# A change to a kernel

A Trainium2 kernel in Tile. Each change is traced through the code before it is run; then its result is given, and at the end why.

## The inputs

The reference program's inputs, by name, type and shape:

~~~text
L0_attn_x: float32 [2, 1024, 128]
L0_attn_Wq: float32 [128, 128]
L0_attn_Wk: float32 [128, 128]
L0_attn_Wv: float32 [128, 128]
L0_attn_Wo: float32 [128, 128]
L0_attn_W_down_kv: float32 [128, 32]
L0_attn_W_up_k: float32 [32, 128]
L0_attn_W_up_v: float32 [32, 128]
L0_ffn_router_w: float32 [160, 128]
L0_ffn_expert_bias: float32 [160]
L0_ffn_w_gate: float32 [160, 64, 128]
L0_ffn_w_down: float32 [160, 128, 64]
L0_ffn_w_gate_shared: float32 [64, 128]
L0_ffn_w_down_shared: float32 [128, 64]
L1_attn_M_init: float32 [128, 128]
L1_attn_eta_w: float32 [128]
L1_attn_eta_b: float32 [1]
L1_attn_alpha_w: float32 [128]
L1_attn_alpha_b: float32 [1]
L1_attn_gate_w: float32 [128]
L1_attn_gate_b: float32 [1]
L1_attn_vg_w1: float32 [128, 128]
L1_attn_vg_w2: float32 [128, 128]
L1_ffn_gate_w: float32 [8, 128]
L1_ffn_w13_weight: float32 [8, 512, 128]
L1_ffn_w2_weight: float32 [8, 128, 256]
~~~

## The kernel

This version passes the check below. Parts that the changes do not touch are left out, as marked.

~~~python
from contextlib import ExitStack
import concourse.bass as bass
import concourse.tile as tile
from concourse import mybir
from concourse.masks import make_identity
from concourse._compat import with_exitstack
F32 = mybir.dt.float32
I32 = mybir.dt.int32
BF16 = mybir.dt.bfloat16
AF = mybir.ActivationFunctionType
ALU = mybir.AluOpType
AX = mybir.AxisListType
PSUM = bass.MemoryType.PSUM
P = 128
B, S = 2, 1024
T = B * S
NT = T // P
NB = T // 512
NH, HD, DL = 16, 8, 32
NG = NH // 4
KT = S // P
CLAMP = 10000.0
DECAY = 0.01 * 0.01
# ... lines 24 to 31 stand in the diff
ONE = 32 * P * PAGES
ROUND = 1.5 * 2.0**23
CH = 64
NCH = S // CH
NE1, INTER1 = 8, 256
EPS = 1e-05
LIMIT = 2000.0
def attention_general(tc, small, xnT, wq_sb, wk_sb, wv_sb, wdn_sb, wuk_sb, wuv_sb, wo_sb,
                      ident, x_sb, ln_stats):
    nc = tc.nc
    with tc.tile_pool(name="gaw", bufs=1) as aw, tc.tile_pool(name="ga2", bufs=2) as a2, \
            tc.tile_pool(name="gps_s", bufs=2, space=PSUM) as ps_s, \
            tc.tile_pool(name="gps_t", bufs=2, space=PSUM) as ps_t, \
            tc.tile_pool(name="gps_o", bufs=1, space=PSUM) as ps_o, \
            tc.tile_pool(name="gps_m", bufs=1, space=PSUM) as ps_m:
        NF = 2 * S - P
        dec = aw.tile([P, NF], F32, tag="dec", name="dec")
        nc.gpsimd.iota(dec, pattern=[[-1, NF]], base=S - P, channel_multiplier=1,
                       allow_small_or_imprecise_dtypes=True)
        nc.scalar.activation(dec, dec, AF.Abs)
        nc.scalar.activation(dec, dec, AF.Exp, scale=-DECAY)
        for b in range(B):
            qT = aw.tile([P, NG, S], F32, tag="qT", name=f"qT_{b}")
            kT = aw.tile([P, NG, S], F32, tag="kT", name=f"kT_{b}")
            vv = aw.tile([P, KT, NG * P], F32, tag="vv", name=f"vv_{b}")
            for blk in range(2):
                cols = slice(b * S + blk * 512, b * S + (blk + 1) * 512)
                own = slice(blk * 512, (blk + 1) * 512)
                for g in range(NG):
                    pq = ps_t.tile([P, 512], F32, tag="t", name="pq")
                    nc.tensor.matmul(pq, wq_sb[:, g, :], xnT[:, cols], start=True, stop=True)
                    nc.scalar.mul(qT[:, g, own], pq, SCALE)
                pkv = ps_m.tile([P, 512], F32, tag="m", name="pkv")
                nc.tensor.matmul(pkv, wk_sb, xnT[:, cols], start=True, stop=False)
                nc.tensor.matmul(pkv, wv_sb, xnT[:, cols], start=False, stop=True)
# ... lines 67 to 72 left out
                for g in range(NG):
                    pk = ps_t.tile([P, 512], F32, tag="t", name="pk")
                    nc.tensor.matmul(pk, wuk_sb[:, g, :], latT, start=True, stop=True)
                    nc.vector.tensor_copy(kT[:, g, own], pk)
# ... lines 77 to 80 left out
            def scores(qt, h, rs):
                g, j = divmod(h, 4)
                rows = slice(32 * j, 32 * j + 32)
# ... lines 84 to 92 left out
                nc.vector.tensor_tensor_reduce(e, e, dec[:, off : off + S], 1.0, -3.0e38,
                                               ALU.mult, ALU.max, m)
# ... lines 95 to 150 left out
def attention_bounded(tc, small, xnT, wq_sb, wkc, wvc, wo_sb, ident, x_sb, ln_stats,
                      up, dn, oh8, eps_t, route0, scattered):
    nc = tc.nc
    with tc.tile_pool(name="bw", bufs=1) as bw, tc.tile_pool(name="bk", bufs=1) as bk, \
            tc.tile_pool(name="bv", bufs=2) as bv, tc.tile_pool(name="bq", bufs=3) as bq, \
            tc.tile_pool(name="be", bufs=4) as be, tc.tile_pool(name="bo", bufs=2) as bo, \
            tc.tile_pool(name="ps_a", bufs=2, space=PSUM) as ps_a, \
            tc.tile_pool(name="ps_b", bufs=4, space=PSUM) as ps_b, tc.manual_schedule():
# ... lines 159 to 174 left out
        def keys(b, g):
# ... lines 176 to 186 left out
            else:
                for blk in range(2):
                    own = slice(blk * 512, (blk + 1) * 512)
# ... lines 190 to 202 left out
        def second():
            own = x_sb[:, KT:NT, :]
# ... lines 205 to 222 left out
            for blk in range(2):
                pt = ps_b.tile([P, 512], F32, tag="b", name="pt")
                for j in range(4):
                    i = 4 * blk + j
                    nc.scalar.activation(x1[:, i, :], own[:, i, :], AF.Identity,
                                         scale=r[:, i : i + 1], bias=nm[:, i : i + 1])
# ... lines 229 to 231 left out
        def queries(u):
            b, qb, g = units[u]
            own = slice(qb * 512, (qb + 1) * 512)
# ... lines 235 to 257 left out
        def largest(u, i, half):
# ... lines 259 to 274 left out
            def after():
# ... lines 276 to 302 left out
        def exps(u, k, half):
# ... lines 304 to 317 left out
            def after():
# ... lines 319 to 326 left out
        def both(*work):
# ... lines 328 to 358 left out
        def sums(u):
# ... lines 360 to 378 left out
        def projected(u, po):
# ... lines 380 to 384 left out
            t = b * KT + 4 * qb
# ... lines 386 to 389 left out
        LEAD, N, U = 11, 9, len(units)
# ... lines 391 to 393 left out
        sent = [scattered(i, 0, 32 if i < NB - 2 else SENT) for i in range(NB - 1)]
# ... lines 395 to 398 left out
        for s in range(-LEAD, end + 4):
# ... lines 400 to 402 left out
            first = v < U and k > 0
            i8 = i - (i > 2)
            if i == 0 and 1 <= v <= U:
                nc.vector.tensor_reduce(pad[:, :, :, HD], mp.pop(v - 1), AX.X, ALU.max, negate=True)
            both(exps(u, k, 1) if second else None, largest(v, i8, 0) if first else None)
# ... lines 408 to 415 left out
            both(exps(u, k, 0) if second else None, largest(v, i8, 1) if first else None)
            if i == 0 and 1 <= v <= U:
                shift(v - 1)
            if k == 5 and 1 <= u < U:
                sums(u - 1)
            if k == 8 and 1 <= u < U:
                divided(u - 1)
            if v == 0 and i != 3:
                next(others, None)
# ... lines 425 to 432 left out
            for blk in range(NB - 1):
                o = s - (N * (4 * blk + 5) + 2)
                for _ in range(when.count(o)):
                    next(routes[blk])
            blk = (s - (N * 5 + 2 + when[-1] + 1)) // (4 * N)
            if 0 <= blk < NB and s < end:
                for g in sent[: blk + 1]:
                    if next(g, sent) is not sent:
# ... lines 441 to 446 stand in the diff
          m0, etaalpha, eta_b, alpha_b, gw, gate_b, vg1, vg2, gw1, w13, w2, out):
    nc = tc.nc
    const = ctx.enter_context(tc.tile_pool(name="const", bufs=1))
    def cst(shape, name):
        return const.tile(shape, F32, tag=name, name=name)
    def load(ap, shape, name):
# ... lines 453 to 467 left out
    small = ctx.enter_context(tc.tile_pool(name="small", bufs=4))
# ... lines 469 to 472 left out
    def ln_block(psum, xnT, blk, xn_of):
        pt = psum.tile([P, 4, P], F32, tag="m", name="pt")
        for i in range(4):
            t = 4 * blk + i
            xn = xn_of(t)
            nc.vector.tensor_scalar(xn, x_sb[:, t, :], mv[:, t, 0:1], rstd[:, t : t + 1],
                                    ALU.subtract, ALU.mult)
            nc.tensor.transpose(pt[:, i, :], xn, ident)
        nc.scalar.copy(xnT[:, blk * 512 : (blk + 1) * 512], pt.rearrange("p a b -> p (a b)"))
    fd = ctx.enter_context(tc.tile_pool(name="fd", bufs=1, space=bass.MemoryType.DRAM))
    xs = fd.tile([P * PAGES, P], F32, tag="xs", name="xs")
    ys = fd.tile([P * PAGES, P], F32, tag="ys", name="ys")
    wt = fd.tile([P * NE, P], F32, tag="wt", name="wt")
    l0w = ExitStack()
    rt = l0w.enter_context(tc.tile_pool(name="rt", bufs=1))
    def rtile(shape, name, dtype=F32):
        return rt.tile(shape, dtype, tag=name, name=name)
    U32 = mybir.dt.uint32
    tri = rtile([P, P], "tri", BF16)
    nc.gpsimd.memset(tri, float(PAGES))
    nc.gpsimd.affine_select(tri, tri, [[1, P]], ALU.is_ge, 0.0, base=-1, channel_multiplier=-1)
    nc.vector.scalar_tensor_tensor(tri, ident, float(ONE), tri, ALU.mult, ALU.add)
    consts = []
    for n, value in enumerate((1.0, float(PAGES), PAGES / P, 1.0 / P)):
        consts.append(rtile([P, P], f"const{n}", BF16))
        nc.gpsimd.memset(consts[n], value)
    ones_h, ahead, of_rows, of_cur = consts
    mid = rtile([P, 1], "mid")
    nc.gpsimd.memset(mid, float(P))
    one_e = rtile([P, NE], "one_e")
    nc.gpsimd.memset(one_e, 1.0)
    page = rtile([P, 1], "page")
    nc.gpsimd.iota(page, pattern=[[0, 1]], base=NE, channel_multiplier=1,
                   allow_small_or_imprecise_dtypes=True)
    floor_t = rtile([P, 1], "floor_t")
    nc.gpsimd.memset(floor_t, 1.0 / PAGES - 0.5 - 0.5 / (P * PAGES))
    rows = rtile([P, NE], "rows")
    nc.gpsimd.memset(rows, 0.0)
    cur = rtile([P, NE], "cur")
    nc.gpsimd.iota(cur, pattern=[[1, NE]], base=1, channel_multiplier=0,
                   allow_small_or_imprecise_dtypes=True)
# ... lines 514 to 535 left out
    def route0(i, psum):
        xn, pr, key, m8, m8s = xn_[i], pr_[i], key_[i], m8_[i], m8s_[i]
# ... lines 538 to 544 left out
        for _ in range(3):
# ... lines 546 to 550 left out
        for j in range(4):
            nc.scalar.activation(xn[:, j, :], x_sb[:, t0 + j, :], AF.Identity,
                                 scale=y[:, j : j + 1], bias=nm[:, j : j + 1])
# ... lines 554 to 572 left out
        nc.scalar.activation(pr, pr, AF.Exp, scale=-1.0)
        nc.scalar.activation(pr, pr, AF.Identity, scale=-1.0, bias=minus)
# ... lines 575 to 587 left out
        for h in range(2):
            pv = psum("pv_r")[:, 0 : 2 * NE].rearrange("p (a e) -> p a e", a=2)
            own = slice(2 * h, 2 * h + 2)
# ... lines 591 to 611 left out
        nc.vector.scalar_tensor_tensor(step, crossed, 1.0 - P * PAGES,
                                       far.unsqueeze(1).to_broadcast([P, 4, NE]),
                                       ALU.mult, ALU.add)
        nc.vector.scalar_tensor_tensor(step, crossed, 33.0, step, ALU.is_ge, ALU.mult)
# ... lines 616 to 621 left out
        nc.vector.scalar_tensor_tensor(rows, more_e, -float(P), count_e, ALU.mult, ALU.add)
        nc.vector.scalar_tensor_tensor(e1, more_e, 1.0, e1, ALU.is_ge, ALU.mult)
        nc.vector.tensor_add(cur, cur, e1)
        nc.vector.tensor_copy(state[:, 0, :], rows)
        nc.vector.tensor_scalar(state[:, 1, :], cur, -float(P), None, ALU.add)
        nc.vector.tensor_copy(given, cum[:, NE - 1 : NE])
        nc.vector.scalar_tensor_tensor(e1, cum, page, one_e, ALU.is_le, ALU.mult,
                                       accum_out=ec[:, i : i + 1])
        yield
    def scattered(i, first, end):
        for n in range(first, end):
            j, k = divmod(n, 8)
            nc.gpsimd.memset(between, 0.0)
            s = nc.gpsimd.indirect_dma_start(
                xs, bass.IndirectOffsetOnAxis(ap=idx[:, 4 * i + j, k : k + 1], axis=0),
# ... lines 637 to 639 left out
            scatters.append(s)
            yield
    with tc.tile_pool(name="aw", bufs=1) as aw:
# ... lines 643 to 655 left out
        rw_sb = load(rw, [P, NE], "rw_sb")
        bias_sb = load(ebias.partition_broadcast(P), [P, NE], "bias_sb")
        wgs_sb = load(wgs, [P, INTER0], "wgs_sb")
        wds_sb = load(wds, [INTER0, P], "wds_sb")
        ea_sb = load(etaalpha, [P, 2], "ea_sb")
        gw_sb = load(gw, [P, 1], "gw_sb")
        ebc = load(eta_b.partition_broadcast(P), [P, 1], "ebc")
        abc = load(alpha_b.partition_broadcast(P), [P, 1], "abc")
        gbc = load(gate_b.partition_broadcast(P), [P, 1], "gbc")
        vg1_sb = load(vg1, [P, P], "vg1_sb")
        vg2_sb = load(vg2, [P, P], "vg2_sb")
        mT = [load(m0, [P, P], f"mT{b}") for b in range(B)]
        gw1_sb = load(gw1, [P, NE1], "gw1_sb")
        zeros = cst([P, P], "zeros")
        nc.gpsimd.memset(zeros, 0.0)
        xsr = xs.rearrange("(r n) d -> r n d", n=PAGES)
# ... lines 672 to 679 stand in the diff
        for i in range(0, NE, 40):
            own = slice(i, i + 40)
            nc.sync.dma_start(wtr[:, own, 0:INTER0], wgr[:, own, :])
            for h in range(2):
                half = slice(64 * h, 64 * h + 64)
                nc.sync.dma_start(wtr[half, own, INTER0:P], wdr[:, own, half])
        xnT = aw.tile([P, T], F32, tag="xnT", name="xnT")
# ... lines 687 to 691 left out
        with tc.tile_pool(name="a0", bufs=2) as a0, \
                tc.tile_pool(name="ps_0", bufs=2, space=PSUM) as ps_0, tc.manual_schedule():
# ... lines 694 to 698 left out
            nc.gpsimd.iota(pos, pattern=[[1, S]], base=0, channel_multiplier=0,
                           allow_small_or_imprecise_dtypes=True)
# ... lines 701 to 717 left out
            def xn_of(t):
                return a0.tile([P, P], F32, tag="xn", name=f"xn_{t}", bufs=4)
# ... lines 720 to 722 left out
            nc.tensor.matmul(pwv, w1T, wuv_sb.rearrange("p (h c) -> p h c", c=32)[:, :, 0:HD],
                             start=True, stop=True)
            ln_block(ps_0, xnT, 0, xn_of)
            nc.vector.tensor_copy(wkc.rearrange("p a b -> p (a b)"), pwk)
            nc.vector.tensor_copy(wvc, pwv)
            nn = once([P, 2, NH], "nn")
# ... lines 729 to 734 stand in the diff
                nc.vector.tensor_reduce(nn[:, i, :], sqw[i].rearrange("p (h c) -> p h c", c=32),
                                        AX.X, ALU.add)
            pn = ps_0.tile([P, 2 * NH], F32, tag="m", name="pn_w")
            nc.tensor.matmul(pn, ones, nn.rearrange("p a b -> p (a b)"), start=True, stop=True)
            nc.vector.tensor_reduce(oh8, ident[:, HD::32], AX.X, ALU.add)
            c_pn = once([P, 2], "c_pn")
            for n, c in enumerate((DECAY, -DECAY)):
                nc.vector.tensor_scalar(c_pn[:, n : n + 1], oh8, -c, c, ALU.mult, ALU.add)
# ... lines 743 to 747 left out
            fl = aw.tile([1, 1], I32, tag="fl", name="fl")
            nc.vector.tensor_reduce(fl, n2, AX.X, ALU.min)
            nc.scalar.activation(up, pos, AF.Exp, scale=c_pn[:, 0:1])
            nc.scalar.activation(dn, pos, AF.Exp, scale=c_pn[:, 1:2])
        flag = nc.values_load(fl[0:1, 0:1], min_val=0, max_val=1,
                              skip_runtime_bounds_check_because="the result of a comparison")
        with tc.If(flag > 0) as cond:
            attention_bounded(tc, small, xnT, wq_sb, wkc, wvc, wo_sb, ident, x_sb, ln_stats,
                              up, dn, oh8, eps_t, route0, scattered)
        with cond.Else():
            with tc.tile_pool(name="a1", bufs=2) as a1, \
                    tc.tile_pool(name="ps_1", bufs=2, space=PSUM) as ps_1:
                for t in range(KT, NT):
                    ln_stats(t)
                nc.scalar.activation(rstd[:, KT:NT], mv[:, KT:NT, 1], AF.Sqrt, bias=eps_t)
                nc.vector.reciprocal(rstd[:, KT:NT], rstd[:, KT:NT])
                for blk in (2, 3):
                    ln_block(ps_1, xnT, blk,
                             lambda t: a1.tile([P, P], F32, tag="xn", name=f"xn_{t}"))
            attention_general(tc, small, xnT, wq_sb, wk_sb, wv_sb, wdn_sb, wuk_sb, wuv_sb, wo_sb,
                              ident, x_sb, ln_stats)
            with tc.tile_pool(name="ps_r", bufs=4, space=PSUM) as ps_r:
                for i in range(NB - 1):
                    for _ in route0(i, lambda name: ps_r.tile([P, 512], F32, tag="r", name=name)):
                        pass
                    for _ in scattered(i, 0, 32 if i < NB - 2 else SENT):
                        pass
    with tc.tile_pool(name="fw", bufs=1) as fw, tc.tile_pool(name="fs", bufs=3) as fs, \
            tc.tile_pool(name="ps_g", bufs=4, space=PSUM) as ps_g, \
            tc.tile_pool(name="ps_o", bufs=1, space=PSUM) as ps_o, \
            tc.tile_pool(name="ps_s", bufs=3, space=PSUM) as ps_s:
        def ftile(shape, name):
            return fw.tile(shape, F32, tag=name, name=name)
        def side(shape, name):
            return ps_s.tile(shape, F32, tag="s", name=name)
        cD1 = fd.tile([KT, NE1 * B * P], F32, tag="cD1", name="cD1")
        l0b = ExitStack()
        l0p = l0b.enter_context(tc.tile_pool(name="l0p", bufs=1))
        wg_sb = l0p.tile([P, NE * INTER0], F32, tag="wg_sb", name="wg_sb")
# ... lines 787 to 798 stand in the diff
                         (m8s_, [P, 4, 8])):
            a.append(ftile(shape, f"last{len(last_of)}"))
            last_of.append(a)
        def shared(i):
            t0 = 4 * i
            pt = side([P, 4, P], "pt")
            for j in range(4):
                nc.tensor.transpose(pt[:, j, :], xn_[i][:, j, :], ident)
            xT = fs.tile([P, 512], F32, tag="xsh", name="xsh", bufs=3)
            nc.vector.tensor_copy(xT, pt.rearrange("p a b -> p (a b)"))
            yield
            g_ps = ps_g.tile([INTER0, 512], F32, tag="g", name="gs_ps")
            nc.tensor.matmul(g_ps, wgs_sb, xT, start=True, stop=True)
            hh = fs.tile([INTER0, 512], F32, tag="hsh", name="hsh", bufs=1)
            nc.scalar.activation(hh, g_ps, AF.Silu)
            po = side([P, 4, P], "po_s")
            for j in range(4):
                nc.tensor.matmul(po[:, j, :], hh[:, j * P : (j + 1) * P], wds_sb,
                                 start=True, stop=True)
# ... lines 818 to 824 stand in the diff
            nc.vector.scalar_tensor_tensor(left, ec, NE - 0.5, ec, ALU.is_lt, ALU.mult,
                                           accum_out=e1)
            eb = fs.tile([P, P], F32, tag="eb", name="eb", bufs=1)
# ... lines 828 to 833 stand in the diff
            for i in range(NB):
                key, pr, m8, m8s = key_[i], pr_[i], m8_[i], m8s_[i]
                sm = fs.tile([P, 4], F32, tag="sm", name="sm")
                nc.vector.reciprocal(m8, m8)
                nc.vector.tensor_reduce(sm, m8, AX.X, ALU.add, negate=True)
                nc.vector.tensor_scalar(sm, sm, 1e-09, None, ALU.add)
                nc.vector.reciprocal(sm, sm)
                junk = fs.tile([P, NE], F32, tag="junk", name="junk", bufs=1)
                for j in range(4):
                    own = w8[:, 4 * i + j, :]
                    for k in range(8):
                        nc.vector.scalar_tensor_tensor(junk, key[:, j, :], m8s[:, j, k : k + 1],
                                                       pr[:, j, :], ALU.is_equal, ALU.mult,
                                                       accum_out=own[:, k : k + 1])
                        yield
                    nc.vector.reciprocal(own, own)
                    nc.vector.tensor_scalar(own, own, sm[:, j : j + 1], -ROUTED_SCALE,
                                            ALU.mult, ALU.mult)
        xsr = xs.rearrange("(r n) d -> r n d", n=PAGES)
        GP = 8
        xg, hg, wx_g = {}, {}, {}
        def fetched(n):
            xp = p3.tile([P, GP, P], F32, tag="xp", name="xp")
            ld = nc.sync.dma_start(xp, xsr[:, n * GP : (n + 1) * GP, :]).ins
            for s in scatters:
                tc.add_manual_dep(ld, s.name, mybir.DependencyInfo(mybir.DependencyClass.Sync,
# ... lines 860 to 866 stand in the diff
                    nc.gpsimd.indirect_dma_start(
# ... lines 868 to 873 stand in the diff
            for h in range(2):
                pt = side([P, 4, P], "pt_x")
                for q in range(4):
                    nc.tensor.transpose(pt[:, q, :], xp[:, 4 * h + q, :], ident)
                if h:
                    nc.vector.tensor_copy(xT[:, 4:8, :], pt)
                else:
                    nc.scalar.copy(xT[:, 0:4, :], pt)
            xg[n] = xT
        def opened(n):
# ... lines 884 to 897 stand in the diff
                for s in range(2):
                    e = n * GP + 2 * m + s
                    nc.tensor.matmul(g_ps[64 * s : 64 * s + 64, m, :],
                                     wg_sb[:, e * INTER0 : (e + 1) * INTER0],
                                     xT[:, 2 * m + s, :], start=True, stop=True)
            hg[n] = p2.tile([P, GP // 2, P], F32, tag="hg", name="hg")
            nc.scalar.activation(hg[n], g_ps, AF.Silu)
        def closed(n):
            h = hg.pop(n)
            y = p2.tile([P, GP, P], F32, tag="y", name="y")
            y_ps = [ps_g.tile([P, 512], F32, tag="g", name="y_ps") for _ in range(2)]
            wx = wx_g.pop(n, None)
            parts_ = {}
            for s in range(2):
                half = slice(64 * s, 64 * s + 64)
                if wx is None:
                    yv = y_ps[s].rearrange("p (a b) -> p a b", b=P)
                    todo = [(yv[:, m, :], h[half, m, :], wd_sb[half, n * GP // 2 + m, :])
                            for m in range(GP // 2)]
                    to = y.rearrange("p (a b) d -> p a b d", b=2)[:, :, s, :]
                else:
                    yv = y_ps[s].rearrange("p (a b) -> p a b", b=INTER0)
                    todo = [(yv[:, q, :], h[half, q, :], wx[half, q, INTER0:P]) for q in range(GP)]
                    to = y[:, :, 64 * s : 64 * s + 64]
                parts_[s] = yv, todo, to
            for pair in zip(parts_[0][1], parts_[1][1]):
                for o, lhs, rhs in pair:
                    nc.tensor.matmul(o, lhs, rhs, start=True, stop=True)
# ... lines 926 to 959 stand in the diff
            return a.rearrange("p (b k) c -> p b k c", b=B)[:, :, p, :]
        def roots(p):
            rt = fs.tile([P, 2, B], F32, tag="rt", name="rt")
            nc.scalar.activation(rt[:, 0, :], of_pair(mv, p)[:, :, 1], AF.Sqrt, bias=eps_t)
            nc.scalar.activation(rt[:, 1, :], of_pair(mv, p)[:, :, 1], AF.Sqrt, scale=float(P))
            return rt
        def normal(p, rt, name):
            r = fs.tile([P, B], F32, tag="rp", name="rp")
            nc.vector.reciprocal(r, rt[:, 0, :])
            nm = fs.tile([P, B], F32, tag="nmr", name="nmr")
            nc.vector.scalar_tensor_tensor(nm, of_pair(mv, p)[:, :, 0], -1.0, r, ALU.mult, ALU.mult)
            xn = f2.tile([P, B, P], F32, tag=name, name=name)
            for b in range(B):
                nc.scalar.activation(xn[:, b, :], x_sb[:, b * KT + p, :], AF.Identity,
                                     scale=r[:, b : b + 1], bias=nm[:, b : b + 1])
            return xn, r
        def turned_pair(xn, name):
            pt = side([P, B, P], "pt")
            for b in range(B):
                nc.tensor.transpose(pt[:, b, :], xn[:, b, :], ident)
# ... lines 980 to 992 stand in the diff
            kw = kws[p % 2]
            nc.vector.reciprocal(kn, kn)
            nc.vector.tensor_mul(kw[:, :, 0:2], h1.unsqueeze(1).to_broadcast([P, B, 2]),
                                 kn.unsqueeze(2).to_broadcast([P, B, 2]))
            yield
            pz = side([P, B, 2], "pz")
            for b in range(B):
                nc.tensor.matmul(pz[:, b, :], xnT[:, b, :], ea_sb, start=True, stop=True)
            sg = fs.tile([P, B, 2], F32, tag="sg", name="sg")
            for n in range(2):
                nc.scalar.activation(sg[:, :, n], pz[:, :, n], AF.Tanh, scale=0.5,
                                     bias=half_b[:, n : n + 1])
            pk = side([P, B, 4], "pk_m")
            for b in range(B):
                nc.tensor.matmul(pk[:, b, :], xn[:, b, :], kw[:, b, :], start=True, stop=True)
            km = fs.tile([P, B, 2], F32, tag="km", name="km")
            nc.vector.tensor_copy(km, pk[:, :, 0:2])
            dm = fs.tile([P, B, 2], F32, tag="dm", name="dm")
            nc.vector.tensor_sub(dm, pk[:, :, 2:4], km)
            yield
            pg = side([P, B, 2], "pg")
            nc.tensor.matmul(pg.rearrange("p a b -> p (a b)"), gwb,
                             km.rearrange("p a b -> p (a b)"), start=True, stop=True)
            gate = fs.tile([P, B, 2], F32, tag="gate", name="gate")
            nc.scalar.activation(gate, pg, AF.Tanh, scale=0.5 / CH, bias=half_b[:, 2:3])
            pe = side([P, 2, B, 2], "pe")
            for c in range(2):
                nc.tensor.matmul(pe[:, c].rearrange("p a b -> p (a b)"), hmb[:, c, :],
                                 sg.rearrange("p a b -> p (a b)"), start=True, stop=True)
            pe = pe.rearrange("p c b x -> p b c x")
            am = fs.tile([P, B, 2], F32, tag="am", name="am")
            bk = fs.tile([P, B, 2], F32, tag="bk", name="bk")
            nc.vector.tensor_scalar(gate, gate, 0.5, 0.5, ALU.mult, ALU.add)
            nc.vector.scalar_tensor_tensor(am, pe[:, :, :, 1], -1.0, gate, ALU.add, ALU.mult)
# ... lines 1027 to 1036 stand in the diff
            for c in range(2):
                last = p == KT - 1 and c == 1
                own = slice(c * CH, (c + 1) * CH)
                pa = side([P, B, CH], "pa")
# ... lines 1041 to 1050 stand in the diff
                hs = fs.tile([P, B], F32, tag="hs", name="hs")
                for b in range(B):
                    nc.scalar.activation(siT[:, b, own], ph[:, b, :], AF.Silu,
                                         accum_out=hs[:, b : b + 1])
# ... lines 1055 to 1060 stand in the diff
                                     start=True, stop=False)
                    nc.tensor.matmul(pe[:, b, :], hs[:, b : b + 1].to_broadcast([P, P]), vg2_sb,
                                     start=False, stop=True)
                ss = fs.tile([P, B], F32, tag="ss", name="ss")
                news = []
                for b in range(B):
                    new = f2.tile([P, P], F32, tag=f"new{b}", name="new")
                    nc.vector.scalar_tensor_tensor(new, pe[:, b, :], bk[:, b, c : c + 1], kept[b],
                                                   ALU.mult, ALU.add)
                    sq = f2.tile([P, P], F32, tag="sq", name="sq_n")
                    nc.scalar.activation(sq, new, AF.Square, accum_out=ss[:, b : b + 1])
                    news.append(new)
# ... lines 1073 to 1075 left out
                nr = fs.tile([P, B], F32, tag="nr", name="nr")
                nc.scalar.activation(nr, pn, AF.Sqrt, scale=1.0 / 900.0)
                nc.scalar.activation(idle, eps_t[0:1, :], AF.Silu)
                nc.vector.tensor_scalar(nr, nr, 1e-06 / 30.0, 1.0, ALU.add, ALU.max)
                nc.vector.reciprocal(nr, nr)
                for b in range(B):
                    nc.vector.tensor_scalar(mT[b], news[b], nr[:, b : b + 1], None, ALU.mult)
                yield
        def finished(p):
            outT, siT = made.pop(p)
# ... lines 1086 to 1091 left out
            for b in range(B):
                ln_stats(b * KT + p)
# ... lines 1094 to 1096 left out
            xn, _ = normal(p, rt, "xn2")
            yield
            x2T[p] = turned_pair(xn, "x2T")
            yield
            pl = side([P, B, NE1], "pl_g")
            for b in range(B):
                nc.tensor.matmul(pl[:, b, :], x2T[p][:, b, :], gw1_sb, start=True, stop=True)
            top = tops[p % 2]
            l8 = fs.tile([P, B, NE1], F32, tag="l8", name="l8")
            chosen = fs.tile([P, B, NE1], F32, tag="chosen", name="chosen")
            both = fs.tile([P, B], F32, tag="both", name="both")
            for b in range(B):
                nc.vector.max(l8[:, b, :], pl[:, b, :])
            nc.vector.tensor_add(both, l8[:, :, 0], l8[:, :, 1])
            pr = fs.tile([P, B, NE1], F32, tag="pr1", name="pr_g")
            nc.vector.scalar_tensor_tensor(pr, pl, 2.0, both.unsqueeze(2).to_broadcast([P, B, NE1]),
                                           ALU.mult, ALU.subtract)
            nc.scalar.activation(pr, pr, AF.Tanh, scale=0.5)
            nc.vector.tensor_copy(top[:, :, 0:2], l8[:, :, 0:2])
            for b in range(B):
                nc.vector.match_replace(chosen[:, b, :], top[:, b, :], pl[:, b, :], FAR)
            nc.vector.tensor_scalar(chosen, chosen, FAR, None, ALU.is_equal)
            yield
            nc.vector.scalar_tensor_tensor(pr, pr, 1.0, chosen, ALU.add, ALU.mult)
# ... lines 1121 to 1123 left out
            cT = f2.tile([NE1, B * P], F32, tag="cT2", name="cT2")
# ... lines 1125 to 1130 left out
        def experts1(p):
            cs, xT = xcs.pop(p), x2T.pop(p).rearrange("p a b -> p (a b)")
            o_ps = ps_o.tile([P, 512], F32, tag="o", name="og_ps")[:, : B * P]
            xc, hw = {}, {}
            def weighted(e):
                xc[e] = f3.tile([P, B * P], F32, tag="xc", name="xc")
                nc.vector.tensor_mul(xc[e], xT, cs[:, e, :])
            def product(ps, e, part, rhs):
                for h in range(2):
                    at = (4 * e + 2 * part + h) * P
                    nc.tensor.matmul(ps[:, h, :], w13_sb[:, at : at + P], rhs, start=True, stop=True)
# ... lines 1142 to 1147 left out
            for e in range(NE1):
                g_ps = ps_g.tile([P, 2, B * P], F32, tag="g", name="gg_ps")
                product(g_ps, e, 0, xT)
                hh = f3.tile([P, 2, B * P], F32, tag="hh", name="hh_g")
                nc.scalar.activation(hh, g_ps, AF.Silu)
                yield
                u_ps = ps_g.tile([P, 2, B * P], F32, tag="g", name="u_ps")
                product(u_ps, e, 1, xc.pop(e))
# ... lines 1156 to 1158 left out
                nc.vector.tensor_mul(hw[e], hh, u_ps)
# ... lines 1160 to 1163 left out
            o_sb = f2.tile([P, B, P], F32, tag="o_sb", name="o_sb")
# ... lines 1165 to 1171 left out
            for b in range(B):
                nc.sync.dma_start(outr[:, b * KT + p, :], x_sb[:, b * KT + p, :])
            yield
        def gathered():
            late = []
            def add(t, k, gt):
                nc.vector.scalar_tensor_tensor(x_sb[:, t, :], gt, w8[:, t, k : k + 1],
                                               x_sb[:, t, :], ALU.mult, ALU.add)
                if k == 7:
                    ln_stats(t)
            for p in range(KT):
                for t in (p, KT + p):
                    for k in range(8):
                        gt = f3.tile([P, P], F32, tag="gt", name="gt", bufs=24)
                        nc.gpsimd.indirect_dma_start(
                            gt, None, ys, bass.IndirectOffsetOnAxis(ap=idx[:, t, k : k + 1], axis=0))
                        late.append((t, k, gt))
                        if len(late) > 16:
                            add(*late.pop(0))
# ... lines 1191 to 1194 left out
        def steps(g, n=1):
            for _ in range(n):
                next(g, None)
        w = weights()
        with tc.manual_schedule():
            last = route0(NB - 1, lambda name: ps_g.tile([P, 512], F32, tag="g", name=name))
# ... lines 1201 to 1206 stand in the diff
            steps(last, 2)
            steps(last, 2)
            steps(beside[1])
            steps(last, 2)
            for _ in last:
                pass
# ... lines 1213 to 1237 stand in the diff
        f2 = layer1.enter_context(tc.tile_pool(name="f2", bufs=2))
        f3 = layer1.enter_context(tc.tile_pool(name="f3", bufs=3))
        w13_sb = f1.tile([P, NE1 * 2 * INTER1], F32, tag="w13_sb", name="w13_sb")
        w2_sb = f1.tile([P, NE1 * 2, P], F32, tag="w2_sb", name="w2_sb")
        with tc.manual_schedule():
            sums = gathered()
            steps(sums)
# ... lines 1245 to 1268 stand in the diff
                            after = [finished(s)]
                        for f in after:
# ... lines 1271 to 1277 stand in the diff
                        opened.pop(0)
            while opened:
                for _ in opened.pop(0):
                    pass
        layer1.close()
    l0w.close()
def _laid_out(np, d):
    def heads(w):
        n = w.shape[0]
        padded = np.zeros((n, NH, 32), w.dtype)
# ... lines 1288 to 1290 left out
    return {
# ... lines 1292 to 1301 left out
        "wg": d["L0_ffn_w_gate"].reshape(NE * INTER0, P).T,
        "wd": d["L0_ffn_w_down"].transpose(0, 2, 1).reshape(NE * INTER0, P),
# ... lines 1304 to 1317 left out
def kernel(**inputs):
# ... lines 1319 to 1323 left out
    for name, a in _laid_out(np, {k: np.asarray(v) for k, v in inputs.items()}).items():
        a = np.ascontiguousarray(a)
        arrays[f"in_{name}"] = a
        args.append(nc.dram_tensor(f"in_{name}", a.shape, mybir.dt.from_np(a.dtype),
                                   kind="ExternalInput").ap())
    args.append(nc.dram_tensor("out_x", (T, P), F32, kind="ExternalOutput").ap())
# ... lines 1330 to 1333 left out
~~~

## The check

Each version is built for the chip and then run in the instruction-level simulator with its race detector on. The run must end, and the outputs must be finite and agree with the reference within bounds. A version can fail by a data race, a semaphore race, a deadlock, NaN or inf, wrong values, a read of memory that it has not written, or a refusal by the build. The simulator fills memory that was never written with NaN and refuses most reads of bytes that still belong to an earlier tile. Tile gives a tile its slot at its first write; tiles of one tag take their slots in the order in which the code first writes them, while other ready work may be reordered; a deadlock over slots is found when the kernel is built.

## Change 1, to the kernel above

~~~diff
--- before.py
+++ after.py
@@ -24,8 +24,8 @@
 SCALE = 1.0 / (128.0**0.5 + 1e-08)
 NE, INTER0 = 160, 64
 ROUTED_SCALE = 2.5
-SENT = 8
-SOME = 96
+SENT = 12
+SOME = 88
 MORE = 128
 PAGES = NE + MORE
 FAR = -3.0e38
@@ -441,6 +441,9 @@
                         break
         sums(U - 1)
         divided(U - 1)
+        for g in sent:
+            for _ in g:
+                pass
         projected(U - 1, pair("po")[:, 0, :])
 @with_exitstack
 def model(ctx, tc, x, wq, wk, wv, wo, wdown, wupk, wupv, rw, ebias, wg, wd, wgs, wds,
@@ -672,8 +675,8 @@
         for i in range(0, PAGES, 18):
             nc.sync.dma_start(xsr[:, i : i + 18, :], zeros.unsqueeze(1).to_broadcast([P, 18, P]))
         ysr = ys.rearrange("(r n) d -> r n d", n=PAGES)
-        for i in range(NE + SOME, PAGES, 16):
-            nc.sync.dma_start(ysr[:, i : i + 16, :], zeros.unsqueeze(1).to_broadcast([P, 16, P]))
+        for i in range(NE + SOME, PAGES, 8):
+            nc.sync.dma_start(ysr[:, i : i + 8, :], zeros.unsqueeze(1).to_broadcast([P, 8, P]))
         wtr = wt.rearrange("(e p) c -> p e c", p=P)
         wgr = wg.rearrange("p (e c) -> p e c", c=INTER0)
         wdr = wd.rearrange("(e p) d -> p e d", p=INTER0)
@@ -729,6 +732,30 @@
             sqw = [once([P, NG * P], f"sqw{i}") for i in range(2)]
             wf = wq_sb.rearrange("p a b -> p (a b)")
             nc.gpsimd.tensor_mul(sqw[0], wf, wf)
+            prow = rtile([P, 1], "prow")
+            nc.gpsimd.iota(prow, pattern=[[0, 1]], base=0, channel_multiplier=1,
+                           allow_small_or_imprecise_dtypes=True)
+            hm = rtile([P, 2], "hm")
+            nc.gpsimd.memset(hm, 0.0)
+            for c in range(2):
+                nc.gpsimd.memset(hm[64 * c : 64 * c + 64, c : c + 1], 1.0 / CH)
+            hmb = rtile([P, 2, P], "hmb")
+            nc.gpsimd.tensor_copy(hmb, hm.unsqueeze(2).to_broadcast([P, 2, P]))
+            h1 = rtile([P, 2], "h1")
+            nc.gpsimd.tensor_scalar(h1, hm, float(CH), None, ALU.mult)
+            kws = []
+            for n in range(2):
+                kws.append(rtile([P, B, 4], f"kw{n}"))
+                nc.gpsimd.tensor_copy(kws[n][:, :, 2:4], h1.unsqueeze(1).to_broadcast([P, B, 2]))
+            gwb = rtile([P, P], "gwb")
+            nc.gpsimd.tensor_copy(gwb, gw_sb.to_broadcast([P, P]))
+            half_b = rtile([P, 3], "half_b")
+            for n, a in enumerate((ebc, abc, gbc)):
+                nc.gpsimd.tensor_scalar(half_b[:, n : n + 1], a, 0.5, None, ALU.mult)
+            tops = []
+            for n in range(2):
+                tops.append(rtile([P, B, 8], f"top{n}"))
+                nc.gpsimd.memset(tops[n], -FAR)
             nc.scalar.activation(sqw[1], pwk, AF.Square)
             ln_block(ps_0, xnT, 1, xn_of)
             for i in range(2):
@@ -787,12 +814,6 @@
         nq = NE * INTER0 // 4
         wdr = wd.rearrange("(n p) d -> p n d", p=P)
         wd_sb = l0p.tile([P, NE // 2, P], F32, tag="wd_sb", name="wd_sb")
-        for i in range(4):
-            nc.sync.dma_start(wg_sb[:, i * nq : (i + 1) * nq], wg[:, i * nq : (i + 1) * nq])
-            nc.sync.dma_start(wd_sb[:, 20 * i : 20 * i + 20, :], wdr[:, 20 * i : 20 * i + 20, :])
-        prow = ftile([P, 1], "prow")
-        nc.gpsimd.iota(prow, pattern=[[0, 1]], base=0, channel_multiplier=1,
-                       allow_small_or_imprecise_dtypes=True)
         w8 = ftile([P, NT, 8], "w8")
         last_of = []
         for a, shape in ((xn_, [P, 4, P]), (pr_, [P, 4, NE]), (key_, [P, 4, NE]), (m8_, [P, 4, 8]),
@@ -818,7 +839,8 @@
             nc.vector.tensor_add(x_sb[:, t0 : t0 + 4, :], x_sb[:, t0 : t0 + 4, :], po)
             yield
         widx = fw.tile([P, MORE], U32, tag="widx", name="widx")
-        count = fw.tile([1, 1], mybir.dt.int32, tag="count", name="count")
+        count = fw.tile([1, 1], I32, tag="count", name="count")
+        erow = fw.tile([1, MORE], I32, tag="erow", name="erow")
         def further():
             e1 = fs.tile([P, 1], F32, tag="e1", name="e1")
             left = fs.tile([P, NB], F32, tag="left", name="left")
@@ -828,6 +850,7 @@
             nc.vector.tensor_copy(eb, e1.to_broadcast([P, P]))
             pe = side([P, P], "pe_r")
             nc.tensor.matmul(pe, eb, ident, start=True, stop=True)
+            nc.vector.tensor_scalar(erow, pe[0:1, :], float(P), None, ALU.mult)
             nc.vector.tensor_scalar(widx, pe, float(P), prow, ALU.mult, ALU.add)
             nc.vector.tensor_scalar(count, given[0:1, :], -float(NE), None, ALU.add)
         def weights():
@@ -860,7 +883,7 @@
                                                                    mybir.DependencyReason.DATA),
                                   reason="rows of the page")
             xg[n] = xp
-            if n * GP >= NE:
+            if n * GP >= NE and n not in wx_g:
                 wx = p3.tile([P, GP, P], F32, tag="wx", name="wx")
                 for q in range(GP):
                     c = n * GP + q - NE
@@ -868,6 +891,14 @@
                         wx[:, q, :], None, wt,
                         bass.IndirectOffsetOnAxis(ap=widx[:, c : c + 1], axis=0))
                 wx_g[n] = wx
+        def by_sp(groups):
+            for n in groups:
+                wx_g[n] = l0p.tile([P, GP, P], F32, tag=f"wx{n}", name="wx_s")
+                for q in range(GP):
+                    c = n * GP + q - NE
+                    at = nc.sync.value_load(erow[0:1, c : c + 1], min_val=0, max_val=(NE - 1) * P)
+                    nc.sync.dma_start(wx_g[n][:, q, :], wt[bass.ds(at, P), :])
+                    yield
         def turned(n):
             xp = xg[n]
             xT = p2.tile([P, GP, P], F32, tag="xT", name="xT")
@@ -884,14 +915,16 @@
             xT = xg.pop(n)
             if n in wx_g:
                 hg[n] = p2.tile([P, GP, P], F32, tag="hx", name="hx")
-                for h in range(2):
-                    g_ps = ps_g.tile([INTER0, 4, P], F32, tag="g", name="gx_ps")
-                    for q in range(4):
-                        nc.tensor.matmul(g_ps[:, q, :], wx_g[n][:, 4 * h + q, 0:INTER0],
-                                         xT[:, 4 * h + q, :], start=True, stop=True)
-                    for s in range(2):
-                        nc.scalar.activation(hg[n][64 * s : 64 * s + 64, 4 * h : 4 * h + 4, :],
-                                             g_ps, AF.Silu)
+                g_ps = ps_g.tile([P, GP // 2, P], F32, tag="g", name="gx_ps")
+                for q in range(GP):
+                    half = slice(64 * (q % 2), 64 * (q % 2) + 64)
+                    nc.tensor.matmul(g_ps[half, q // 2, :], wx_g[n][:, q, 0:INTER0], xT[:, q, :],
+                                     start=True, stop=True)
+                both = hg[n].rearrange("p (a b) d -> p a b d", b=2)
+                for s in range(2):
+                    for to in range(2):
+                        nc.scalar.activation(both[64 * to : 64 * to + 64, :, s, :],
+                                             g_ps[64 * s : 64 * s + 64], AF.Silu)
                 return
             g_ps = ps_g.tile([P, GP // 2, P], F32, tag="g", name="g_ps")
             for m in range(GP // 2):
@@ -926,34 +959,15 @@
             nc.scalar.copy(parts_[0][2], parts_[0][0])
             nc.vector.tensor_copy(parts_[1][2], parts_[1][0])
             nc.sync.dma_start(ysr[:, n * GP : (n + 1) * GP, :], y)
-        def pages(groups, beside):
+        def pages(groups, beside, loads):
             for n in range(-2, len(groups) + 2):
                 for ahead, step in ((2, fetched), (0, turned), (-1, opened), (-2, closed)):
                     if 0 <= n + ahead < len(groups):
                         step(groups[n + ahead])
                 for _ in range(4):
                     next(beside, None)
-        hm = ftile([P, 2], "hm")
-        nc.gpsimd.memset(hm, 0.0)
-        for c in range(2):
-            nc.gpsimd.memset(hm[64 * c : 64 * c + 64, c : c + 1], 1.0 / CH)
-        hmb = ftile([P, 2, P], "hmb")
-        nc.gpsimd.tensor_copy(hmb, hm.unsqueeze(2).to_broadcast([P, 2, P]))
-        h1 = ftile([P, 2], "h1")
-        nc.gpsimd.tensor_scalar(h1, hm, float(CH), None, ALU.mult)
-        kws = []
-        for n in range(2):
-            kws.append(ftile([P, B, 4], f"kw{n}"))
-            nc.gpsimd.tensor_copy(kws[n][:, :, 2:4], h1.unsqueeze(1).to_broadcast([P, B, 2]))
-        gwb = ftile([P, P], "gwb")
-        nc.gpsimd.tensor_copy(gwb, gw_sb.to_broadcast([P, P]))
-        half_b = ftile([P, 3], "half_b")
-        for n, a in enumerate((ebc, abc, gbc)):
-            nc.gpsimd.tensor_scalar(half_b[:, n : n + 1], a, 0.5, None, ALU.mult)
-        tops = []
-        for n in range(2):
-            tops.append(ftile([P, B, 8], f"top{n}"))
-            nc.gpsimd.memset(tops[n], -FAR)
+                for _ in range(2):
+                    next(loads, None)
         idle = ftile([1, 1], "idle")
         outr = out.rearrange("(n p) d -> p n d", p=P)
         def of_pair(a, p):
@@ -980,13 +994,13 @@
             xT = f2.tile([P, B, P], F32, tag=name, name=name, bufs=3)
             nc.scalar.copy(xT, pt)
             return xT
-        ready, made, x2T, xcs = {}, {}, {}, {}
+        ready, made, x1T, x2T, xcs = {}, {}, {}, {}, {}
         def prepared(p):
             rt = roots(p)
             yield
             xn, r = normal(p, rt, "xn1")
             yield
-            xnT = turned_pair(xn, "x1T")
+            xnT = x1T[p] = turned_pair(xn, "x1T")
             kn = fs.tile([P, B], F32, tag="kn", name="kn")
             nc.vector.tensor_mul(kn, rt[:, 1, :], r)
             nc.vector.tensor_scalar(kn, kn, EPS, None, ALU.max)
@@ -1027,10 +1041,10 @@
             nc.vector.tensor_scalar(am, am, 0.25, 1.0, ALU.mult, ALU.add)
             nc.vector.scalar_tensor_tensor(bk, pe[:, :, :, 0], 1.0, gate, ALU.add, ALU.mult)
             nc.vector.scalar_tensor_tensor(bk, bk, 0.1 / (CH * CH), km, ALU.mult, ALU.mult)
-            ready[p] = xnT, am, bk, dm
+            ready[p] = am, bk, dm
             yield
         def memory(p):
-            xnT, am, bk, dm = ready.pop(p)
+            xnT = x1T.pop(p)
             outT = f2.tile([P, B, P], F32, tag="outT", name="outT")
             siT = f2.tile([P, B, P], F32, tag="siT", name="siT")
             made[p] = outT, siT
@@ -1041,10 +1055,6 @@
                 for b in range(B):
                     nc.tensor.matmul(pa[:, b, :], mT[b], xnT[:, b, own], start=True, stop=True)
                 nc.vector.tensor_copy(outT[:, :, own], pa)
-                kept = []
-                for b in range(B if not last else 0):
-                    kept.append(f2.tile([P, P], F32, tag=f"kp{b}", name="kp"))
-                    nc.scalar.activation(kept[b], mT[b], AF.Copy, scale=am[:, b, c : c + 1])
                 yield
                 ph = side([P, B, CH], "ph")
                 nc.tensor.matmul(ph, vg1_sb, outT[:, :, own], start=True, stop=True)
@@ -1055,6 +1065,11 @@
                 yield
                 if last:
                     return
+                am, bk, dm = ready[p]
+                kept = []
+                for b in range(B):
+                    kept.append(f2.tile([P, P], F32, tag=f"kp{b}", name="kp"))
+                    nc.scalar.activation(kept[b], mT[b], AF.Copy, scale=am[:, b, c : c + 1])
                 pe = side([P, B, P], "pe_n")
                 for b in range(B):
                     nc.tensor.matmul(pe[:, b, :], dm[:, b, c : c + 1].to_broadcast([P, P]), mT[b],
@@ -1201,6 +1216,10 @@
             behind = scattered(NB - 2, SENT, 32)
             beside = [shared(i) for i in range(NB)]
             steps(last)
+            nc.vector.memset(wg_sb[0:1, 0:1], 0.0)
+            for i in range(4):
+                nc.sync.dma_start(wg_sb[:, i * nq : (i + 1) * nq], wg[:, i * nq : (i + 1) * nq])
+                nc.sync.dma_start(wd_sb[:, 20 * i : 20 * i + 20, :], wdr[:, 20 * i : 20 * i + 20, :])
             steps(behind, 32)
             steps(beside[0])
             steps(last, 3)
@@ -1213,25 +1232,27 @@
             for _ in scattered(NB - 1, 0, 32):
                 pass
             further()
+            loads = by_sp(range(NE // GP, (NE + SOME) // GP - 1, 2))
+            steps(loads, 24)
             for i in range(NB):
                 for _ in beside[i]:
-                    pass
-            steps(w, 96)
+                    steps(w, 9)
+                steps(w, 9)
         some = (NE + SOME) // GP
         more = nc.values_load(count[0:1, 0:1], min_val=0, max_val=MORE,
                               skip_runtime_bounds_check_because="full pages of 8 T rows")
         with tc.tile_pool(name="p2", bufs=2) as p2, tc.tile_pool(name="p3", bufs=3) as p3:
             with tc.manual_schedule():
                 first, own = list(range(NE // GP, some)), list(range(NE // GP))
-                mixed = []
-                while first or own:
-                    mixed += own[:2] + first[:1]
-                    first, own = first[1:], own[2:]
-                pages(mixed, w)
+                mixed, own = own[:2], own[2:]
+                for n in range(len(first)):
+                    mixed += first[n : n + 1] + own[: 1 + n % 2]
+                    own = own[1 + n % 2 :]
+                pages(mixed + own, w, loads)
                 for _ in w:
                     pass
             with tc.If(more > SOME):
-                pages(list(range(some, PAGES // GP)), iter(()))
+                pages(list(range(some, PAGES // GP)), iter(()), iter(()))
         l0b.close()
         layer1 = ExitStack()
         f1 = layer1.enter_context(tc.tile_pool(name="f1", bufs=1))
@@ -1245,24 +1266,51 @@
             nc.sync.dma_start(w13_sb, w13)
             nc.sync.dma_start(w2_sb, w2.rearrange("(n p) d -> p n d", p=P))
             steps(sums, 15)
-            nxt, after, opened = prepared(0), [], []
-            for _ in range(5):
+            nxt, main = prepared(0), memory(0)
+            steps(nxt, 3)
+            steps(main)
+            steps(sums, 2)
+            steps(main)
+            steps(nxt)
+            steps(sums, 2)
+            steps(nxt)
+            for _ in range(2):
+                steps(main)
+                steps(sums, 2)
+            nxt, after, opened = prepared(1), [finished(0)], []
+            steps(main)
+            steps(sums, 2)
+            steps(main)
+            steps(after[0], 2)
+            steps(sums, 2)
+            steps(main)
+            steps(after[0])
+            steps(sums, 4)
+            steps(nxt)
+            steps(main)
+            for _ in range(3):
+                steps(after[0])
                 steps(nxt)
                 steps(sums, 2)
-            for s in range(KT + 2):
+            steps(nxt)
+            for s in range(1, KT + 2):
                 main = memory(s) if s < KT else iter(())
                 nxt = prepared(s + 1) if s + 1 < KT else iter(())
                 for j in range(NE1):
-                    if j == 5 and 0 <= s - 1 < KT:
+                    if j == (3 if s == 1 else 5) and s - 1 < KT:
                         opened.append(experts1(s - 1))
                     if j % 4 == 3:
                         if j == 3:
                             steps(nxt)
-                        for f in after:
-                            steps(f)
+                        if j == 7:
+                            for f in after:
+                                steps(f)
                         steps(main)
                     for e in opened:
                         steps(e)
+                    if j == 3:
+                        for f in after:
+                            steps(f)
                     if j % 4 != 3:
                         steps(main)
                         if j == 6 and s < KT:
@@ -1271,7 +1319,7 @@
                             steps(f)
                     if j > 3:
                         steps(nxt)
-                    steps(sums, 2)
+                    steps(sums, 4 if s == 1 and j < 3 else 2)
                     if opened:
                         steps(opened[-1])
                     if len(opened) > 1 and j == 6:
~~~

### Trace

1. Hunks in order.
- Constants: SENT 8→12, SOME 96→88.
- `attention_bounded`: drains `sent` before the last `projected`.
- Zero fill of `ysr`: step 16→8.
- `prow`, `hm`, `hmb`, `h1`, `kws`, `gwb`, `half_b`, `tops` move from `fw` to `rt`.
- `wg_sb`/`wd_sb` loads move behind a memset.
- New `erow` [1,128] I32, written from PSUM `pe[0:1, :]`.
- `fetched` skips groups already in `wx_g`; new `by_sp` makes tiles `wx{n}` in `l0p`.
- `opened`: one PSUM tile, 64-row halves.
- `pages` gains `loads`; `mixed` is reordered.
- `x1T` dict; `ready` without pop; `kept` moved later.
- The layer 1 prologue is unrolled, with new step counts.

2. Constants. (160+88)/8 = 31, so groups 20..30 are always run and 31..35 sit under `tc.If(more > SOME)`. The zero fill covers 248, 256, .. 280, each 8 wide, ending at 288. `scattered(NB - 2, SENT, 32)` continues at 12 where `32 if i < NB - 2 else SENT` stopped. The drain finishes any remainder before the branch ends. Closed.

3. Moved constants. `gw_sb`, `ebc`, `abc`, `gbc` are loaded before the `a0` block. `rt` closes only at `l0w.close()`, after layer 1. `const` tiles such as `zeros` are likewise requested while `rt` and `aw` are open. All of these operands are SBUF, so GpSimd may touch them. Closed.

4. Weight loads. `nc.vector.memset(wg_sb[0:1, 0:1], 0.0)` precedes the DMA that rewrites that element; Tile orders the overlap. All four quarters load before `pages` reads them.

5. `erow`: VectorE reads PSUM `pe` and writes SBUF, which is legal. 128 columns match `MORE`. Column c holds 128·expert. Can it exceed 159·128? `ALU.is_lt` with `NE - 0.5` zeroes entries equal to 160, so an unused page gives 0, within `max_val=(NE - 1) * P`. `value_load` on sync follows the write of `erow`. The source `wt[bass.ds(at, P), :]` has 128 rows and is filled by the sync loads for all 160 experts. Closed on values.

6. `by_sp` trips. `range(20, 30, 2)` gives 20, 22, 24, 26, 28: five groups, 40 loads. `steps(loads, 24)` covers exactly 20, 22, 24. `pages` takes 2 per trip. Group 26 is entered in the first trip. Group 28 is entered at load 33, the fifth trip. `mixed` is own0, own1, 20, own, 21, own, own, 22, ..; group 26 is at index 17 and is fetched on trip 18, while 28 at index 22 comes later. Both tiles exist by then, so `n not in wx_g` skips the Pool fetch. Own groups used: 2 + (six ones + five twos) = 18, and `mixed + own` adds the last 2. 31 groups in all.

7. Space. The new tiles are [128,8,128] F32, 4096 B each with separate tags and one slot each: 5·4096 = 20480 B in `l0p`, which stays open under `p2` and `p3`. Sum per partition at that point:
- `l0p`: wg_sb 40960, wd_sb 40960, new 20480 = 102400.
- `p2`: (xT 4096 + hx 4096 + hg 2048 + y 4096)·2 = 28672.
- `p3`: (xp 4096 + wx 4096)·3 = 24576. Running 155648.
- `fs`: xsh 6144, hsh 2048, eb 512, junk 640, about 24 small tags at 32·3 = 2304: 11648. Running 167296.
- `fw`: w8 512, last_of 2048+2560+2560+128+128 = 7424, widx 512, erow 512, two of 32: 9024. Running 176320.
- const: x_sb 8192, ident 512, ones 512, rw 640, bias 640, wgs 256, wds 512, vg1 and vg2 1024, mT 1024, zeros 512, small about 384: about 14208. Running 190528.

8. `rt` and the routing lists. `route0(i, ...)` for i = 0, 1, 2 runs before `fw` opens, while `shared(i)` reads `xn_[i]` and `weights()` reads `key_[i]`, `pr_[i]`, `m8_[i]`, `m8s_[i]` for all four i. The first three of each must therefore persist: 3·7424 = 22272, if shaped and typed like the printed last one. Running 212800. Printed `rt` tiles, `mid`, `page` and `floor_t` aside: tri and four BF16 consts 1280, one_e/rows/cur 1920, moved constants 1024+512+about 320 = 1856. Running 217856. Is that over? The Trainium skill's SBUF page gives 224 KiB less 16 KiB of descriptor scratch, about 208 KiB = 212992. The sum is over by 4864 B before `idx`, `state`, `e1`, `cum`, `step` and `crossed` are counted. With those, about 9 KiB more. Without the change the same list is 217856 − 20480 − 512 = 196864, plus that scratch near 206000, which fits. The list declarations and the allocator's scratch setting are in left-out lines, so the cap itself is the uncertain part.

9. `opened`. Output `g_ps[half, q // 2, :]` starts at partition 0 or 64, M = 64, one bank. The two halves are different quadrants, so a `start` clears only its own. `both[64*to.., :, s, :]` gets `g_ps[64*s..]`, so q = 2a + s lands in both halves, as `h[half, q, :]` in `closed` needs. Closed.

10. Layer 1. `prepared` has five yields; `x1T[p]` is set in step 3 and `ready[p]` in step 5. Prologue: 3 steps, memory twice (needs only `x1T[0]`), 2 steps, then memory reads `ready[0]`. Closed. `prepared(1)` gets 1+3+1 = 5 steps before s = 1. The eight prologue memory steps fit four yields per chunk if one lies in the left-out lines after `news.append`.

11. `sums`: if each step is one add, pair p needs 16(p+1). Prologue: 16+2+2+4 = 24, then 2+2+4 gives 32 before `prepared(1)`: exact. Then +6 = 38, and s = 1 gives 12 more before j = 3: 50 against 48 for `prepared(2)`. s = 2: 60+6 = 66 against 64. Closed on that reading.

12. `finished(0)` gets 2+1+3 steps, then j = 0..2: nine before `experts1(0)` at j = 3. Later pairs get seven before j = 5, the same count as before the change. `kept` still reads `mT` before `tensor_scalar(mT[b], ...)` rewrites it. `am`, `bk`, `dm` have three slots and two live sets.

13. Weighing. Ordering, values and first writes close in steps 2 to 6 and 9 to 12. What remains is step 8: 20480 B more where the printed and forced tiles already exceed the usable partition. It would be met first, at build, on every schedule. The forecast is a refusal for lack of SBUF, weakened by the unseen scratch setting and list declarations.

Verdict before the run: the build refuses it (chance of passing: 42 in 100).

### Result

The version was refused by the build.

~~~text
ValueError: Not enough space for pool "p3" with 24 kb per partition, max_allocated=0 in MemoryType.SB. There was 6.0625 kb per partition left
  Pool allocated at kernel.py:1244
  line 1379, in kernel: model(tc, *args)
~~~

## Trying a fix

Step 8 of the trace found this: the five `wx{n}` tiles take 20 KiB of `l0p`. `p3` asks 24 KiB, 6.0625 remain, so 17.9375 must go. Four shared `wx` slots replace eight (16 KiB); `hg` joins tag `hx` (4 KiB). The later SP loads must await released slots.

~~~diff
--- before.py
+++ after.py
@@ -885,5 +885,5 @@
             xg[n] = xp
             if n * GP >= NE and n not in wx_g:
-                wx = p3.tile([P, GP, P], F32, tag="wx", name="wx")
+                wx = l0p.tile([P, GP, P], F32, tag="wx", name="wx", bufs=4)
                 for q in range(GP):
                     c = n * GP + q - NE
@@ -894,5 +894,5 @@
         def by_sp(groups):
             for n in groups:
-                wx_g[n] = l0p.tile([P, GP, P], F32, tag=f"wx{n}", name="wx_s")
+                wx_g[n] = l0p.tile([P, GP, P], F32, tag="wx", name="wx_s", bufs=4)
                 for q in range(GP):
                     c = n * GP + q - NE
@@ -934,5 +934,5 @@
                                      wg_sb[:, e * INTER0 : (e + 1) * INTER0],
                                      xT[:, 2 * m + s, :], start=True, stop=True)
-            hg[n] = p2.tile([P, GP // 2, P], F32, tag="hg", name="hg")
+            hg[n] = p2.tile([P, GP, P], F32, tag="hx", name="hg")[:, : GP // 2, :]
             nc.scalar.activation(hg[n], g_ps, AF.Silu)
         def closed(n):
@@ -967,5 +967,5 @@
                 for _ in range(4):
                     next(beside, None)
-                for _ in range(2):
+                for _ in range(2 if n > 4 else 0):
                     next(loads, None)
         idle = ftile([1, 1], "idle")
~~~

`p3` now asks 12 KiB with 14.0625 left. Group 26 loads in trips 5 to 8, after `closed(20)` in trip 4; group 28 starts in trip 9, after `closed(22)`. At most four `wx` tiles live at once, and both groups exist before trips 15 and 20 fetch them. Two `hx` slots cover `opened` before `closed`. The risk is a fault in layer 1 or in `value_load` that the refusal hid. Chance of passing: 77 in 100.

The patched version passed the check.

The patched version passed, so its pools fit and its slot order holds in the simulator; it was not run on a chip. The patch cures the fault. It starts the loads of groups 26 and 28 seven trips later, still before the trips that would fetch them, and the five tiles give up their own slots. "At most four `wx` tiles live at once" counts `mixed` only: under `tc.If`, `fetched(35)` comes in trip 2 before `closed(31)`, so a fifth tile waits. No hunk was tested alone.

## Why change 1 failed

The rule comes from the message: all pools open together must fit the partition, including one opened early for later work. Before the change `l0p` held `wg_sb` and `wd_sb`, and Pool's rotating slots in `p3` were the place for fetched weights. Without the added tiles and the 512 bytes of `erow`, 26.5625 KiB would have been free, so `p3` fitted with 2.5625 KiB to spare.

On a chip. The build refuses this version, so no program exists and nothing reaches a chip.

The trace in hindsight. Step 8 decided it, on the sum that step 7 began: 217856 bytes against about 208 KiB, over by about 4900. The size was an estimate: with its guess of about 9 KiB more, the overrun would be near 14080 bytes, while the message gives 18368. That guess and the cap rested on left-out lines, and the list declarations stay unseen. Steps 10 to 12 rested partly on left-out lines too; the refused build could not test them. The patched version leaves those layer 1 lines as they are, and it passed.

To carry over. When a change adds tiles to a pool that stays open under later pools, count for each tag its largest tile times its slots, and add up all the pools that are open together, including tiles whose work is already finished. A loop that gives each value its own tag adds, for each value, a full tile times that tag's slots.
